# Extending the tensor-engine and scalar-engine route for the scan's input term to both channel halves, with new unit assignments and a re-ordered load queue

A Trainium2 kernel in raw Bass, reviewed for correctness before it was run.

## The reference

~~~python
import numpy as np
import jax
import jax.numpy as jnp
def _softmax(x, axis=-1):
    return jax.nn.softmax(x, axis=axis)
def _gelu(x):
    return jax.nn.gelu(x, approximate=True)
def _silu(x):
    return jax.nn.silu(x)
def _sigmoid(x):
    return jax.nn.sigmoid(x)
def _layernorm(x, axis=-1, eps=1e-05):
    m = jnp.mean(x, axis=axis, keepdims=True)
    v = jnp.var(x, axis=axis, keepdims=True)
    return (x - m) / jnp.sqrt(v + eps)
def _scatter_add(tgt, idx, src, axis=0):
    return tgt.at[idx].add(src)
def _segment_sum(src, seg, n):
    return jax.ops.segment_sum(src, seg, n)
kernel_name = 'mk_adaln_d1_jaxref_r4_d3448b'
def setup_inputs(seed: int=0):
    np.random.seed(seed)
    _w = jnp.asarray
    def _L0_attn_setup():
        import jax, jax.numpy as jnp
        import numpy as np
        D_MODEL = 256
        D_INNER = 512
        D_STATE = 16
        D_CONV = 4
        DT_RANK = 64
        BATCH = 2
        SEQ = 256
        LN_EPS = 1e-05
        def _mk_layer(key):
            k = jax.random.split(key, 5)
            return {'in_proj': jax.random.normal(k[0], (2 * D_INNER, D_MODEL)) * 0.02, 'conv_w': jax.random.normal(k[1], (D_INNER, 1, D_CONV)) * 0.2, 'conv_b': jnp.zeros((D_INNER,)), 'x_proj': jax.random.normal(k[2], (DT_RANK + 2 * D_STATE, D_INNER)) * 0.02, 'dt_w': jax.random.normal(k[3], (D_INNER, DT_RANK)) * 0.02, 'dt_b': jnp.full((D_INNER,), -4.6), 'A_log': jnp.log(jnp.tile(jnp.arange(1.0, D_STATE + 1.0), (D_INNER, 1))), 'D': jnp.ones((D_INNER,)), 'out_proj': jax.random.normal(k[4], (D_MODEL, D_INNER)) * 0.02}
        def _mamba(x, in_proj, conv_w, conv_b, x_proj, dt_w, dt_b, A_log, Dp, out_proj):
            Bb, L, _ = x.shape
            xz = jnp.einsum('bld,ed->ble', x, in_proj)
            xi, z = jnp.split(xz, 2, axis=-1)
            xc = jnp.transpose(xi, (0, 2, 1))
            xc = jax.lax.conv_general_dilated(xc, conv_w, (1,), [(D_CONV - 1, 0)], dimension_numbers=('NCH', 'OIH', 'NCH'), feature_group_count=D_INNER)
            xc = xc + conv_b[None, :, None]
            xi = jax.nn.silu(jnp.transpose(xc, (0, 2, 1)))
            dbc = jnp.einsum('bld,ed->ble', xi, x_proj)
            dt, Bm, Cm = jnp.split(dbc, [DT_RANK, DT_RANK + D_STATE], axis=-1)
            dt = jax.nn.softplus(jnp.einsum('blr,dr->bld', dt, dt_w) + dt_b)
            A = -jnp.exp(A_log)
            dA = jnp.exp(dt[..., None] * A)
            dBx = (dt * xi)[..., None] * Bm[:, :, None, :]
            def step(h, inp):
                a, bx, c = inp
                h = a * h + bx
                return (h, jnp.einsum('bds,bs->bd', h, c))
            h0 = jnp.zeros((Bb, D_INNER, D_STATE), x.dtype)
            _, ys = jax.lax.scan(step, h0, (jnp.moveaxis(dA, 1, 0), jnp.moveaxis(dBx, 1, 0), jnp.moveaxis(Cm, 1, 0)))
            y = jnp.moveaxis(ys, 0, 1) + xi * Dp
            y = y * jax.nn.silu(z)
            return jnp.einsum('ble,de->bld', y, out_proj)
        key = jax.random.key(seed)
        kx, kf, kb = jax.random.split(key, 3)
        inp = {'x': jax.random.normal(kx, (BATCH, SEQ, D_MODEL), jnp.float32)}
        for pref, kk in (('f_', kf), ('b_', kb)):
            for name, v in _mk_layer(kk).items():
                inp[pref + name] = v
        inp['ln_g'] = jnp.ones((D_MODEL,))
        inp['ln_b'] = jnp.zeros((D_MODEL,))
        return inp
    _L0_attn_in = _L0_attn_setup()
    def _L0_ffn_setup():
        import jax, jax.numpy as jnp
        import numpy as np
        D_IN, D_HID = (256, 1024)
        def _ternary(key, shape):
            return jax.random.randint(key, shape, -1, 2).astype(jnp.float32)
        def _tlin(x, w, s):
            return jnp.einsum('bsi,oi->bso', x, w) * s
        key = jax.random.key(seed)
        ks = jax.random.split(key, 12)
        inv = lambda fan: 1.0 / np.sqrt(fan).astype(np.float32)
        return {'x': jax.random.normal(ks[0], (4, 512, D_IN), dtype=jnp.float32), 'w1_w': _ternary(ks[1], (D_HID, D_IN)), 'w1_s': jax.random.uniform(ks[2], (D_HID,), dtype=jnp.float32) * inv(D_IN), 'w2_w': _ternary(ks[3], (D_HID, D_IN)), 'w2_s': jax.random.uniform(ks[4], (D_HID,), dtype=jnp.float32) * inv(D_IN), 'h1_w': _ternary(ks[5], (D_HID, D_HID)), 'h1_s': jax.random.uniform(ks[6], (D_HID,), dtype=jnp.float32) * inv(D_HID), 'h2_w': _ternary(ks[7], (D_HID, D_HID)), 'h2_s': jax.random.uniform(ks[8], (D_HID,), dtype=jnp.float32) * inv(D_HID), 'w3_w': _ternary(ks[9], (D_IN, D_HID)), 'w3_s': jax.random.uniform(ks[10], (D_IN,), dtype=jnp.float32) * inv(D_HID)}
    _L0_ffn_in = _L0_ffn_setup()
    _L0_c = _w((lambda *s: np.random.randn(*s).astype(np.float32) * 0.05)(2, 256))
    _L0_wmod = _w((lambda *s: np.random.randn(*s).astype(np.float32) * 0.05)(256, 6 * 256) * 256 ** (-0.5))
    _d = {'L0_attn_x': _L0_attn_in['x'], 'L0_attn_f_in_proj': _L0_attn_in['f_in_proj'], 'L0_attn_f_conv_w': _L0_attn_in['f_conv_w'], 'L0_attn_f_conv_b': _L0_attn_in['f_conv_b'], 'L0_attn_f_x_proj': _L0_attn_in['f_x_proj'], 'L0_attn_f_dt_w': _L0_attn_in['f_dt_w'], 'L0_attn_f_dt_b': _L0_attn_in['f_dt_b'], 'L0_attn_f_A_log': _L0_attn_in['f_A_log'], 'L0_attn_f_D': _L0_attn_in['f_D'], 'L0_attn_f_out_proj': _L0_attn_in['f_out_proj'], 'L0_attn_b_in_proj': _L0_attn_in['b_in_proj'], 'L0_attn_b_conv_w': _L0_attn_in['b_conv_w'], 'L0_attn_b_conv_b': _L0_attn_in['b_conv_b'], 'L0_attn_b_x_proj': _L0_attn_in['b_x_proj'], 'L0_attn_b_dt_w': _L0_attn_in['b_dt_w'], 'L0_attn_b_dt_b': _L0_attn_in['b_dt_b'], 'L0_attn_b_A_log': _L0_attn_in['b_A_log'], 'L0_attn_b_D': _L0_attn_in['b_D'], 'L0_attn_b_out_proj': _L0_attn_in['b_out_proj'], 'L0_attn_ln_g': _L0_attn_in['ln_g'], 'L0_attn_ln_b': _L0_attn_in['ln_b'], 'L0_ffn_w1_w': _L0_ffn_in['w1_w'], 'L0_ffn_w1_s': _L0_ffn_in['w1_s'], 'L0_ffn_w2_w': _L0_ffn_in['w2_w'], 'L0_ffn_w2_s': _L0_ffn_in['w2_s'], 'L0_ffn_h1_w': _L0_ffn_in['h1_w'], 'L0_ffn_h1_s': _L0_ffn_in['h1_s'], 'L0_ffn_h2_w': _L0_ffn_in['h2_w'], 'L0_ffn_h2_s': _L0_ffn_in['h2_s'], 'L0_ffn_w3_w': _L0_ffn_in['w3_w'], 'L0_ffn_w3_s': _L0_ffn_in['w3_s'], 'L0_c': _L0_c, 'L0_wmod': _L0_wmod}
    _x0 = _d['L0_attn_x']
    _d['L0_attn_x'] = jax.random.normal(jax.random.fold_in(jax.random.key(seed), 1), (2, 4096, 256), dtype=_x0.dtype)
    del _x0
    return _d
def reference(L0_attn_x, L0_attn_f_in_proj, L0_attn_f_conv_w, L0_attn_f_conv_b, L0_attn_f_x_proj, L0_attn_f_dt_w, L0_attn_f_dt_b, L0_attn_f_A_log, L0_attn_f_D, L0_attn_f_out_proj, L0_attn_b_in_proj, L0_attn_b_conv_w, L0_attn_b_conv_b, L0_attn_b_x_proj, L0_attn_b_dt_w, L0_attn_b_dt_b, L0_attn_b_A_log, L0_attn_b_D, L0_attn_b_out_proj, L0_attn_ln_g, L0_attn_ln_b, L0_ffn_w1_w, L0_ffn_w1_s, L0_ffn_w2_w, L0_ffn_w2_s, L0_ffn_h1_w, L0_ffn_h1_s, L0_ffn_h2_w, L0_ffn_h2_s, L0_ffn_w3_w, L0_ffn_w3_s, L0_c, L0_wmod):
    def _L0_attn_ref(x, f_in_proj, f_conv_w, f_conv_b, f_x_proj, f_dt_w, f_dt_b, f_A_log, f_D, f_out_proj, b_in_proj, b_conv_w, b_conv_b, b_x_proj, b_dt_w, b_dt_b, b_A_log, b_D, b_out_proj, ln_g, ln_b):
        import jax, jax.numpy as jnp
        import numpy as np
        D_MODEL = 256
        D_INNER = 512
        D_STATE = 16
        D_CONV = 4
        DT_RANK = 64
        BATCH = 2
        SEQ = 256
        LN_EPS = 1e-05
        def _mk_layer(key):
            k = jax.random.split(key, 5)
            return {'in_proj': jax.random.normal(k[0], (2 * D_INNER, D_MODEL)) * 0.02, 'conv_w': jax.random.normal(k[1], (D_INNER, 1, D_CONV)) * 0.2, 'conv_b': jnp.zeros((D_INNER,)), 'x_proj': jax.random.normal(k[2], (DT_RANK + 2 * D_STATE, D_INNER)) * 0.02, 'dt_w': jax.random.normal(k[3], (D_INNER, DT_RANK)) * 0.02, 'dt_b': jnp.full((D_INNER,), -4.6), 'A_log': jnp.log(jnp.tile(jnp.arange(1.0, D_STATE + 1.0), (D_INNER, 1))), 'D': jnp.ones((D_INNER,)), 'out_proj': jax.random.normal(k[4], (D_MODEL, D_INNER)) * 0.02}
        def _mamba(x, in_proj, conv_w, conv_b, x_proj, dt_w, dt_b, A_log, Dp, out_proj):
            Bb, L, _ = x.shape
            xz = jnp.einsum('bld,ed->ble', x, in_proj)
            xi, z = jnp.split(xz, 2, axis=-1)
            xc = jnp.transpose(xi, (0, 2, 1))
            xc = jax.lax.conv_general_dilated(xc, conv_w, (1,), [(D_CONV - 1, 0)], dimension_numbers=('NCH', 'OIH', 'NCH'), feature_group_count=D_INNER)
            xc = xc + conv_b[None, :, None]
            xi = jax.nn.silu(jnp.transpose(xc, (0, 2, 1)))
            dbc = jnp.einsum('bld,ed->ble', xi, x_proj)
            dt, Bm, Cm = jnp.split(dbc, [DT_RANK, DT_RANK + D_STATE], axis=-1)
            dt = jax.nn.softplus(jnp.einsum('blr,dr->bld', dt, dt_w) + dt_b)
            A = -jnp.exp(A_log)
            dA = jnp.exp(dt[..., None] * A)
            dBx = (dt * xi)[..., None] * Bm[:, :, None, :]
            def step(h, inp):
                a, bx, c = inp
                h = a * h + bx
                return (h, jnp.einsum('bds,bs->bd', h, c))
            h0 = jnp.zeros((Bb, D_INNER, D_STATE), x.dtype)
            _, ys = jax.lax.scan(step, h0, (jnp.moveaxis(dA, 1, 0), jnp.moveaxis(dBx, 1, 0), jnp.moveaxis(Cm, 1, 0)))
            y = jnp.moveaxis(ys, 0, 1) + xi * Dp
            y = y * jax.nn.silu(z)
            return jnp.einsum('ble,de->bld', y, out_proj)
        xb = x[:, ::-1, :]
        yf = jax.nn.sigmoid(_mamba(x, f_in_proj, f_conv_w, f_conv_b, f_x_proj, f_dt_w, f_dt_b, f_A_log, f_D, f_out_proj))
        yb = jax.nn.sigmoid(_mamba(xb, b_in_proj, b_conv_w, b_conv_b, b_x_proj, b_dt_w, b_dt_b, b_A_log, b_D, b_out_proj))
        d = 0.5 * (yf + yb[:, ::-1, :])
        mu = jnp.mean(d, axis=-1, keepdims=True)
        var = jnp.var(d, axis=-1, keepdims=True)
        d = (d - mu) * jax.lax.rsqrt(var + LN_EPS) * ln_g + ln_b
        return d + x
    def _L0_ffn_ref(x, w1_w, w1_s, w2_w, w2_s, h1_w, h1_s, h2_w, h2_s, w3_w, w3_s):
        import jax, jax.numpy as jnp
        import numpy as np
        D_IN, D_HID = (256, 1024)
        def _ternary(key, shape):
            return jax.random.randint(key, shape, -1, 2).astype(jnp.float32)
        def _tlin(x, w, s):
            return jnp.einsum('bsi,oi->bso', x, w) * s
        h = jax.nn.silu(_tlin(x, w1_w, w1_s)) * _tlin(x, w2_w, w2_s)
        h = jax.nn.gelu(_tlin(h, h1_w, h1_s), approximate=False)
        h = jax.nn.gelu(_tlin(h, h2_w, h2_s), approximate=False)
        return _tlin(h, w3_w, w3_s)
    x = L0_attn_x
    mod = (_silu(L0_c) @ L0_wmod).reshape(L0_c.shape[0], 6, 1, -1)
    sa, ca, ga, sb, cb, gb = (mod[:, 0], mod[:, 1], mod[:, 2], mod[:, 3], mod[:, 4], mod[:, 5])
    ga = (2 * (ga >= 0) - 1) * jnp.maximum(jnp.abs(ga), 0.25)
    gb = (2 * (gb >= 0) - 1) * jnp.maximum(jnp.abs(gb), 0.25)
    h = _layernorm(x, axis=-1) * (1 + ca) + sa
    x = x + ga * _L0_attn_ref(h, L0_attn_f_in_proj, L0_attn_f_conv_w, L0_attn_f_conv_b, L0_attn_f_x_proj, L0_attn_f_dt_w, L0_attn_f_dt_b, L0_attn_f_A_log, L0_attn_f_D, L0_attn_f_out_proj, L0_attn_b_in_proj, L0_attn_b_conv_w, L0_attn_b_conv_b, L0_attn_b_x_proj, L0_attn_b_dt_w, L0_attn_b_dt_b, L0_attn_b_A_log, L0_attn_b_D, L0_attn_b_out_proj, L0_attn_ln_g, L0_attn_ln_b)
    h = _layernorm(x, axis=-1) * (1 + cb) + sb
    x = x + gb * _L0_ffn_ref(h, L0_ffn_w1_w, L0_ffn_w1_s, L0_ffn_w2_w, L0_ffn_w2_s, L0_ffn_h1_w, L0_ffn_h1_s, L0_ffn_h2_w, L0_ffn_h2_s, L0_ffn_w3_w, L0_ffn_w3_s)
    return x
_drawn_inputs = setup_inputs
def setup_inputs(seed=0):
    import zlib
    import numpy as np
    out = dict(_drawn_inputs(seed))
    spreads = {'L0_attn_f_conv_b': (0.0, 0.1),
     'L0_attn_f_dt_b': (-4.599999904632568, 0.2),
     'L0_attn_f_D': (1.0, 0.2),
     'L0_attn_b_conv_b': (0.0, 0.1),
     'L0_attn_b_dt_b': (-4.599999904632568, 0.2),
     'L0_attn_b_D': (1.0, 0.2),
     'L0_attn_ln_g': (1.0, 0.2),
     'L0_attn_ln_b': (0.0, 0.1)}
    factors = {}
    for name, (base, spread) in spreads.items():
        noise = np.random.default_rng([zlib.crc32(name.encode()), seed]).standard_normal(out[name].shape)
        drawn = base * np.exp(spread * noise) if base else spread * noise
        out[name] = jnp.asarray(drawn.astype(out[name].dtype))
    for name, factor in factors.items():
        out[name] = (out[name] * factor).astype(out[name].dtype)
    return out
~~~

## The kernel before

This version passed the check below.

Parts that the change does not touch are left out, as marked.

~~~python
from contextlib import ExitStack
import concourse.bass as bass
from concourse import mybir
F32 = mybir.dt.float32
F32R = mybir.dt.float32r
BF16 = mybir.dt.bfloat16
I32 = mybir.dt.int32
ALU = mybir.AluOpType
ACT = mybir.ActivationFunctionType
P = 128
BATCH, SEQ, DM = 2, 4096, 256
DI, DS, DCONV, DTR, DH = 512, 16, 4, 64, 1024
LNK = 7
T = 512
NC = SEQ // T
NCH = BATCH * NC
NPASS = 2
NALL = NPASS * NCH
TS = T // P
KM = DM // P
KI = DI // P
KH = DH // P
HALO = DCONV - 1
B0 = DTR
STEPS = DS * KI
EPS = 1e-5
COL_CW, COL_CB, COL_DTB, COL_D, COL_A = 0, 16, 20, 24, 28
NCOL = COL_A + KI * DS
NU = 2 * DS
J_LN, J_X, J_CONV, J_B, J_DT, J_Z = (0, 1), (2, 3, 4, 5), (6, 7, 8, 9), 10, (11, 12, 13, 14), (15, 16, 17, 18)
J_Y, J_OUT, J_C = (19, 20, 21, 22), (23, 24), 25
J_UT = (26, 27)
AT = {J_LN: (0, 2), J_X: (1, 3, 9, 10), J_CONV: (13, 16, 20, 23), J_DT: (32, 35, 44, 49), J_Z: (51, 52, 56, 58),
      J_Y: (45, 60, 14, 17), J_OUT: (31, 40), J_UT: (25, 26)}
AT_LN, AT_X, AT_CONV, AT_DT, AT_Z, AT_Y, AT_OUT, AT_UT = (AT[j] for j in (J_LN, J_X, J_CONV, J_DT, J_Z, J_Y, J_OUT, J_UT))
AT_B, AT_C = 28, 36
NFB = 2
BANK = (0, 1, 0, 1, 0, 1, 0, 1, 0, 1, 1, 1, 1, 0, 1, 0, 1, 0, 1, 1, 0, 1, 0, 0, 0, 0, 0, 0)
START = {J_B: AT_B, J_C: AT_C, **{j: g for jobs, gs in AT.items() for j, g in zip(jobs, gs)}}
FIRST_Z = (56, 58, 51, 37)
FIRST_START = {**START, **dict(zip(J_Z, FIRST_Z))}
AT_ROWS = (16, 21, 26, 30, 32, 37, 41)
R_MOD, R_BANK = 3, 1
TAIL = (J_Y[2], J_Y[3], *J_OUT)
MID = (J_Y[0], J_Y[1], *J_UT)
FRONT = tuple(j for j in START if j not in TAIL and j not in MID)
NDA = 3
NH, NDBX = 8, 4
W_LAG, T_LAG = 4, 5
P_UNITS = (2, 3, 5, 9, 13, 15, 16, 19, 20, 22, 23, 27)
A_UNITS = (19, 22, 25, 28, 31)
NA = len(A_UNITS)
B_UNITS = tuple(k for k in range(NU) if k not in A_UNITS)
NBU = len(B_UNITS)
AT_US = (-5, -4, -3, -2)
D_UNITS = tuple(k for k in range(NU) if k not in P_UNITS)
ND, NP = len(D_UNITS), len(P_UNITS)
ACT_LAG, DVE_LAG = 3, 2
EVAC = (44, 12)
AT_XI, AT_ZS = (24, 31), (24, 31)
AT_XN = 17
AT_EXP = (51, 56)
AT_LNP = (51, 58)
NORM_STAT, NORM_AGGR, RSTD_S = 4, 5, 8
AT_XD = (13, 16, 18, 21)
ADD_S = (29, 0)
U_S = (30, 10)
BP = 4
NB = NU // BP
SINIT = 2
FFN_WEIGHTS = ("w1T", "w2T", "h1T", "h2T", "w3T")
PIECE, HALF = 2 * DH, DH
NPIECE = sum(k * n for k, n in ((DM, DH), (DM, DH), (DH, DH), (DH, DH), (DH, DM))) // (P * PIECE)
PBUF = (0, 1, 2, 3, 4, 5, 0, 1, 2, 3, 0)
P_HELD = tuple(max((k for k in range(n) if PBUF[k] == PBUF[n]), default=None) for n in range(NPIECE))
CAST_AT = (4, 7, 9, 13, 17, 22, 30, 35, 38, 40, 43)
SUM_AT = (10, 10, 18, 18, 27, 28, 33, 36, 41, 43, 48)
XN1_AT, A_AT = 28, 50
SA, CA, GA, SB_, CB_, GB = range(6)
RAW_ROWS = 128
class Chunk:
# ... lines 82 to 102 left out
    def time(self, reverse):
        k = self.d // BATCH
        return (self.c * -1) + (NC - 1 - k) if reverse else self.c + k
def wait(eng, sem, value):
    if not (isinstance(value, int) and value <= 0):
        eng.wait_ge(sem, value)
def adaln_mamba_ffn(nc, a, out, yb_dram, yf_dram, xn_dram, b_dram, w_raw):
# ... lines 110 to 114 left out
    with ExitStack() as ctx:
        def sem(name):
            return ctx.enter_context(nc.semaphore(name))
        def sbuf(c, name, shape, dt=F32):
            return c.enter_context(nc.sbuf_tensor(name, shape, dt))
        bank = [ctx.enter_context(nc.psum_tensor(f"bank{i}", [P, T], F32)) for i in range(8)]
# ... lines 121 to 144 left out
        S = {n: sem(n) for n in SEM_NAMES}
        J = Join(S, x1, base, jx, jy, xn2, gain, norm_c, stat2, mvj, mv2)
        c_dram = nc.dram_tensor("c_dram", (BATCH, DS, T), F32, kind="Internal").ap()
# ... lines 148 to 150 left out
SEM_NAMES = [
# ... lines 152 to 159 left out
class Join:
    FJN, FLN = 10, 5
# ... lines 162 to 217 left out
    def norm(self, dve, ch, step, xn_free):
        S, q, x1, mv, stat = self.S, ch.batch, self.x1, self.mv, self.stat
        if step == 0:
            dve.wait_ge(S["join"], ch.at(self.FJN, self.FJN))
            dve.sem_inc(S["go"], 1)
            wait(dve, S["ln2"], ch.at(self.FLN, -1))
            for s in range(TS):
                ins = dve.bn_stats(stat[:, s, :], x1[:, q, s, :])
# ... lines 226 to 248 left out
class Gains:
    BRANCH, FFN = 13, 8
# ... lines 251 to 279 left out
def mamba(nc, a, bank, ident, cols, mod, gain, norm_c, fcol, any_odd, passes, w1, w2, J, x_v, yb_v, yf_v, xn_v, b_dram,
          c_dram, w_raw, S):
    FB, DA, CB, YB = bank[0:2], bank[2:5], bank[5], bank[6:8]
    fill, drain = [S[f"fill{i}"] for i in range(NFB)], [S[f"drain{i}"] for i in range(NFB)]
    b_in, c_in = (S["b_in0"], S["b_in1"]), (S["c_in0"], S["c_in1"])
    PASS = ("b_", "f_")
    HW = 2 * P
    with ExitStack() as c:
        def sb(name, shape):
            return c.enter_context(nc.sbuf_tensor(f"m_{name}", shape, F32))
# ... lines 290 to 309 left out
        one_r = c.enter_context(nc.sbuf_tensor("m_one_r", [P, 1], BF16))
# ... lines 311 to 323 left out
        def flip(ch):
            return slice(None, None, -1) if rev(ch) else slice(None)
        def has(ch, k):
            return ch.number() is None or 0 <= ch.number() + k < NALL
        def job(ch, i):
            b = BANK[i]
            def count(jobs):
                return sum(BANK[k] == b for k in jobs)
            def before(jobs, start=START):
                return sum(BANK[k] == b and start[k] < start[i] for k in jobs)
            nf, nm, nt = count(FRONT), count(MID), count(TAIL)
# ... lines 335 to 357 left out
        def wait_free(eng, ch, i):
            b, k = job(ch, i)
            wait(eng, drain[b], k)
        def schedule(eng, body, flush, prologue):
            prologue(Chunk(0, 0, 0))
            for n in range(NALL):
                body(Chunk(n // NCH, n % NCH // BATCH, n % BATCH))
            flush(Chunk(NPASS - 1, NC - 1, 1))
        def norms(ch, k):
            return has(ch, k) and ch.go(k).ps == 0
        def unit(ch, k):
# ... lines 369 to 404 left out
        def _(sp):
# ... lines 406 to 411 left out
            def load_x(ch):
                if rev(ch):
                    wait(sp, S["ln"], ch.at(LNK, 0))
                    sp.dma_start(xy[:, :, :], x_v[ch.batch, ch.time(True)]).then_inc(S["x_in"], 16)
                    return
                wait_filled(sp, ch.go(-1), J_LN[1])
                if ch.opens():
                    sp.sem_inc(S["go"], 1)
                    sp.wait_ge(S["xn_out"], 16 * NCH)
                sp.sem_inc(S["go"], 1)
                sp.dma_start(xn[:, :, :], xn_v[ch.batch, ch.time(False)]).then_inc(S["xn_in"], 16)
            def store_xn(ch):
                sp.wait_ge(S["ln"], ch.at(LNK, 7))
                sp.dma_start(xn_v[ch.batch, ch.time(True)], xn[:, :, :]).then_inc(S["xn_out"], 16)
            def store_b(ch):
                wait_drained(sp, ch, J_B)
                sp.dma_start(b_dram[ch.batch], dbB[B0:B0 + DS, :]).then_inc(S["b_st"], 16)
                sp.dma_start(c_dram[ch.batch], dbB[B0 + DS:B0 + 2 * DS, :]).then_inc(S["b_st"], 16)
            def load_b(ch, j):
                wait(sp, S["dbx"], ch.at(NBU, made(BP * (j - 1))))
                if j == 0:
                    sp.sem_inc(S["go"], 1)
                    sp.wait_ge(S["b_st"], ch.at(32, 32))
                s = BP * j % DS
                sp.dma_start(Bs[:, j % 2, :, :], b_dram[ch.batch, s:s + BP, :].partition_broadcast(P)
                             ).then_inc(b_in[j % 2], 16)
            def load_c(ch, n):
                i = ch.at(NP, n)
                wait(sp, S["weigh_p"], i - 1)
                if n == 0:
                    sp.sem_inc(S["go"], 1)
# ... lines 443 to 445 left out
            def store_y(ch):
                wait_drained(sp, ch, J_OUT[0])
                sp.sem_inc(S["go"], 1)
                wait_drained(sp, ch, J_OUT[1])
                y_v = yb_v if rev(ch) else yf_v
                sp.dma_start(y_v[ch.batch, ch.time(rev(ch))], ysb[:, :, :]).then_inc(S["y_out"], 16)
# ... lines 452 to 478 left out
                    sp.sem_inc(S["go"], 1)
                    load_b(ch, j)
            def load_ffn(ch):
                wait_filled(sp, ch, J_Z[-2])
                sp.sem_inc(S["go"], 1)
                wait_filled(sp, ch, J_Z[-1])
                sp.sem_inc(S["go"], 1)
                sp.wait_ge(S["dbx"], ch.at(NBU, 0))
                sp.sem_inc(S["go"], 1)
                sp.wait_ge(S["da"], ch.at(STEPS, 0))
                for k in range(KM):
                    for j in range(3):
                        sp.dma_start(wm(k, j), a["wmod"][k * P:(k + 1) * P, j * T:(j + 1) * T]).then_inc(S["wm2_in"], 16)
                for i, name in enumerate(("ln_g", "ln_b", "w3_s")):
                    sp.dma_start(lng[:, i, :], a[name].partition_broadcast(P)).then_inc(S["lng_in"], 16)
                J.load_base(sp, (0, 0), xn_v, x_v)
                sp.wait_ge(S["y_out"], ch.at(16, -16))
                J.load_y(sp, (0, 0), yf_v, yb_v)
                sp.wait_ge(S["w_raw"], 16 * sum(w.shape[0] // RAW_ROWS for w in w_raw.values()))
                for dst, name, sem in ((w1, "w1T", "w1_in"), (w2, "w2T", "w2_in")):
                    sp.dma_start(dst[:, :, :].bitcast(F32), w_raw[name].rearrange("(k p) n -> p k n", p=P)
                                 ).then_inc(S[sem], 16)
            def body(ch):
                if ch.last():
                    wait_filled(sp, ch, J_Z[-1])
                    load_front(1)
                if ch.ps == 1 and ch.number() == NCH + 1:
                    wait_filled(sp, ch.go(-2), J_OUT[1])
                    load_out(1)
                load_c(ch, 0)
                load_c(ch, 1)
                if has(ch, 2):
                    load_x(ch.go(2))
                if not has(ch, 1):
                    load_ffn(ch)
                load_b(ch, 2)
                load_c(ch, 2)
                load_b(ch, 3)
                load_c(ch, 3)
                load_c(ch, 4)
                load_b(ch, 4)
                load_c(ch, 5)
                load_b(ch, 5)
                load_c(ch, 6)
                if norms(ch, 2):
                    store_xn(ch.go(2))
                load_c(ch, 7)
                load_b(ch, 6)
                if has(ch, 1):
                    store_b(ch.go(1))
                load_c(ch, 8)
                load_c(ch, 9)
                load_b(ch, 7)
                load_c(ch, 10)
                if has(ch, -1):
                    store_y(ch.go(-1))
                load_c(ch, 11)
                if has(ch, 1):
                    load_b(ch.go(1), 0)
                    load_b(ch.go(1), 1)
            def flush(ch):
                store_y(ch)
            schedule(sp, body, flush, prologue)
        @block.tensor
        def _(pe):
            def turn(i, src, ch):
                wait_free(pe, ch, i)
                for s in range(TS):
                    mm = pe.transpose(FB[BANK[i]][:, s * P:(s + 1) * P], src(s), ident[:, :])
                mm.then_inc(fill[BANK[i]], 1)
            def part(ch, i, k, kn, lhsT, rhs, rows=P):
                if k == 0:
                    wait_free(pe, ch, i)
                mm = pe.matmul(FB[BANK[i]][0:rows, :], lhsT, rhs, start=(k == 0), stop=(k == kn - 1))
                if k == kn - 1:
                    mm.then_inc(fill[BANK[i]], 1)
            def front(ch, g):
                q = ch.batch
                for k in range(KM):
                    if g == AT_LN[k]:
                        if k == 0:
                            if rev(ch):
                                pe.wait_ge(S["ln"], ch.at(LNK, 7))
                            else:
                                pe.wait_ge(S["xn_in"], ch.local(16, 16))
                        turn(J_LN[k], lambda s: xn[:, s, k * P:(k + 1) * P], ch)
                for m in range(KI):
                    k = g - AT_X[m]
                    if 0 <= k < KM:
                        if m == 0:
                            if ch.opens() and ch.batch == 0 and k == 0:
                                pe.wait_ge(S["w_in"], 48 * (ch.ps + 1))
                            wait_drained(pe, ch, J_LN[k])
                        part(ch, J_X[m], k, KM, w_in[:, k, m * P:(m + 1) * P], hT[:, k, :])
                    k = g - AT_CONV[m]
                    if 0 <= k < DCONV:
                        if k == 0:
# ... lines 576 to 579 left out
                            if BANK[J_X[m]] != BANK[J_CONV[m]]:
                                wait_drained(pe, ch, J_X[m])
                        o = HALO - k if rev(ch) else k
                        part(ch, J_CONV[m], k, DCONV, diag[:, m * DCONV + k, :], xpre[:, m, o:o + T])
                    if g == AT_DT[m]:
                        if m == 0:
                            wait_drained(pe, ch, J_B)
                        part(ch, J_DT[m], 0, 1, w_dt[:, m * P:(m + 1) * P], dbB[0:DTR, :])
                    k = g - (FIRST_Z if ch.first() else AT_Z)[m]
                    if 0 <= k < KM:
                        part(ch, J_Z[m], k, KM, w_in[:, k, (KI + m) * P:(KI + m + 1) * P], hT[:, k, :])
                    if g == AT_B + m:
                        pe.wait_ge(S["xi"], ch.at(2, m // 2 + 1))
                        part(ch, J_B, m, KI, w_x[:, m, :], xi[:, m, :], B0 + 2 * DS)
                if g == AT_C:
                    rows = B0 + 2 * DS
                    wait_drained(pe, ch, J_B)
                    wait_free(pe, ch, J_C)
                    for t in range(TS):
                        mm = pe.transpose(FB[BANK[J_C]][:, t * rows:(t + 1) * rows], dbB[0:rows, t * P:(t + 1) * P],
                                          ident[0:rows, 0:rows])
                    mm.then_inc(fill[BANK[J_C]], 1)
            def turn_y(ch, g, m):
                if g == AT_Y[m]:
                    half = m // 2
                    if m % 2 == 0:
                        pe.wait_ge(S["y_evac"], ch.at(4, 2 * half + 2))
                    o = m % 2 * P
                    turn(J_Y[m], lambda s: acc[:, s, o:o + P], ch)
            def turn_u(ch, g, m):
                if g == AT_UT[m]:
                    if m == 0:
                        pe.wait_ge(S["u_ready"], ch.at(2, 2))
                    turn(J_UT[m], lambda s: u[ch.batch][:, 2 + m, s * P:(s + 1) * P], ch)
            def fill_a(ch, g):
                for i, k in enumerate(A_UNITS):
                    m = g - (2 * k - 2)
                    if not 0 <= m < 2:
                        continue
                    n, tile = ch.at(NA, i), ch.at(STEPS, 2 * k + m)
                    if m == 0:
                        pe.wait_ge(S["u_scaled"], n + 1)
                    pe.wait_ge(S["scan"], tile - NDA + 1)
                    for s in range(TS):
                        mm = pe.transpose(DA[tile % NDA][:, s * P:(s + 1) * P], uB[:, s, m * P:(m + 1) * P], ident[:, :])
                    mm.then_inc(S["a_fill"], 1)
            def tail(ch, g):
                q = ch.batch
                for m in (2, 3):
                    turn_y(ch, g, m)
                for i in range(2):
                    r = g - AT_OUT[i]
                    if 0 <= r < 4:
                        if r == 0:
                            if i == 0:
                                if ch.opens() and ch.batch == 0:
                                    pe.wait_ge(S["w_out"], 16 * (ch.ps + 1))
                                wait_drained(pe, ch, J_Y[2])
                            wait_free(pe, ch, J_OUT[i])
                        s = 2 * i + r // 2
                        for k in (0, 1) if r % 2 == 0 else (2, 3):
                            mm = pe.matmul(FB[BANK[J_OUT[i]]][:, (r // 2) * DM:(r // 2 + 1) * DM], z[:, q, k, s * P:(s + 1) * P],
                                           w_out[:, k, :], start=(k == 0), stop=(k == KI - 1))
                        if r == 3:
                            mm.then_inc(fill[BANK[J_OUT[i]]], 1)
            def spread_c(ch, k):
                if k not in D_UNITS:
                    return
                n = weighed(k)
                if n == 0:
                    wait_drained(pe, ch, J_C)
                wait(pe, S["weigh_d"], ch.at(ND, n))
                s = DS + k % DS
                for t in range(TS):
# ... lines 654 to 656 left out
            def turn_h(ch, k, b):
                s = k % DS
                if b == 0:
                    if s == 0:
                        wait(pe, S["y_evac"], ch.at(4, 2 * (k // DS)))
                    if k in P_UNITS:
                        pe.wait_ge(S["weigh_p"], ch.at(NP, weighed(k) + 1))
# ... lines 664 to 672 left out
                if b == 1:
                    mm.then_inc(S["turned"], 1)
            def turn_skip(ch, half):
                pe.wait_ge(S["skip"], ch.at(KI, 2 * half + 2))
# ... lines 677 to 763 left out
        def _(act):
            def front(ch, g):
                q = ch.batch
                cv = cols[:, ch.ps, :]
                for half in range(2):
                    m = 2 * half
                    o = u[q][:, m:m + 2, :]
                    if g == AT_EXP[half]:
                        if half == 0:
                            act.preload_act_table_set("natural_log_exp_and_others")
                        for i in (m, m + 1):
                            wait_drained(act, ch, J_DT[i])
                        act.activation(o, o, ACT.Exp, scale=-1.0).then_inc(S["sp_exp"], 1)
                    if g == AT_LNP[half]:
# ... lines 778 to 780 left out
                for k in range(KM):
                    if g == AT_LN[k]:
                        if ch.first() and k == 0:
                            act.wait_ge(S["mod"], 2)
                            act.sem_inc(S["go"], 1)
                        wait_filled(act, ch, J_LN[k])
                        act.activation(hT[:, k, :], FB[BANK[J_LN[k]]][:, :], ACT.Identity, bias=mod[:, k, q:q + 1],
                                       scale=mod[:, 2 + k, q:q + 1]).then_inc(drain[BANK[J_LN[k]]], 1)
                lo = 0 if rev(ch) else HALO
                for m in range(KI):
                    if g == AT_X[m] + KM - 1:
                        if m == 0:
                            wait(act, S["halo"], ch.at(2, -2))
                            act.wait_ge(S["init"], SINIT)
                            act.copy(xpre[:, :, T:] if rev(ch) else xpre[:, :, 0:HALO],
                                     no_halo[:, :, :] if ch.opens() else halo[:, q, :, :]).then_inc(S["halo"], 1)
                        wait_filled(act, ch, J_X[m])
                        act.copy(xpre[:, m, lo:lo + T], FB[BANK[J_X[m]]][:, :]).then_inc(drain[BANK[J_X[m]]], 1)
                        if m == KI - 1:
                            for i in (KI - 2, KI - 1):
                                wait_drained(act, ch, J_X[i])
                            act.wait_ge(S["halo"], ch.at(2, 1))
                            act.copy(halo[:, q, :, :], xpre[:, :, 0:HALO] if rev(ch) else xpre[:, :, T:]
                                     ).then_inc(S["halo"], 1)
                    if g == AT_CONV[m] + DCONV - 1:
                        wait_filled(act, ch, J_CONV[m])
                        b = BANK[J_CONV[m]]
                        act.activation(u[q][:, m, :], FB[b][:, :], ACT.Identity,
                                       bias=cv[:, COL_CB + m:COL_CB + m + 1]).then_inc(drain[b], 1)
                    if g == (FIRST_Z if ch.first() else AT_Z)[m] + KM - 1:
                        wait_filled(act, ch, J_Z[m])
                        b = BANK[J_Z[m]]
                        act.copy(z[:, q, m, :], FB[b][:, :]).then_inc(drain[b], 1)
                if g == AT_B + KI - 1:
                    wait(act, S["b_st"], ch.at(32, 0))
                    rows = B0 + 2 * DS
                    wait_filled(act, ch, J_B)
                    act.copy(dbB[0:rows, :], FB[BANK[J_B]][0:rows, :]).then_inc(drain[BANK[J_B]], 1)
                if g == AT_C:
                    rows = B0 + 2 * DS
                    wait(act, S["c_fill"], ch.at(ND, -ND))
                    wait_filled(act, ch, J_C)
                    turned = FB[BANK[J_C]][:, 0:TS * rows].rearrange("p (t s) -> p t s", s=rows)
                    act.copy(Ct[:, q, :, :], turned[:, :, B0:]).then_inc(drain[BANK[J_C]], 1)
                for m in range(KI):
                    if g == AT_DT[m]:
                        wait_filled(act, ch, J_DT[m])
                        bias = cv[:, COL_DTB + m:COL_DTB + m + 1]
                        b = BANK[J_DT[m]]
                        act.activation(u[q][:, m, :], FB[b][:, :], ACT.Abs, bias=bias)
                        act.activation(dt[q][:, m, :], FB[b][:, :], ACT.Relu, bias=bias).then_inc(drain[b], 1)
            def xi_silu(ch, g):
                for half in range(2):
                    if g == AT_XI[half]:
                        if half == 0:
                            wait(act, S["u_ready"], ch.at(2, 0))
                        m = 2 * half
                        for i in (m, m + 1):
                            wait_drained(act, ch, J_CONV[i])
                        act.activation(xi[:, m:m + 2, :], u[ch.batch][:, m:m + 2, :], ACT.Silu).then_inc(S["xi"], 1)
            def scale_skip(ch, g):
                for m in range(KI):
                    if g == AT_XD[m]:
                        if m == 0:
                            act.wait_ge(S["xi"], ch.at(2, 2))
                            act.sem_inc(S["go"], 1)
                            wait(act, S["y_turned"], ch.at(2, 0))
                        col = COL_D + m
                        act.activation(xD[:, m, :], xi[:, m, :], ACT.Copy, scale=cols[:, ch.ps, col:col + 1]
# ... lines 850 to 855 left out
            def z_silu(ch, g):
                for half in range(2):
                    if g == AT_ZS[half]:
                        m = 2 * half
                        for i in (m, m + 1):
                            wait_drained(act, ch, J_Z[i])
                        o = z[:, ch.batch, m:m + 2, :]
                        act.activation(o, o, ACT.Silu).then_inc(S["z"], 1)
            def evacuate(ch, half):
                before = (ch, 0) if half else (ch.go(-1), 2) if has(ch, -1) else None
                if before:
                    wait_filled(act, before[0], J_Y[before[1]])
                    act.sem_inc(S["go"], 1)
                    wait_filled(act, before[0], J_Y[before[1] + 1])
                    act.sem_inc(S["go"], 1)
                act.wait_ge(S["y_turned"], ch.at(2, half + 1))
                for b in range(2):
                    act.copy(acc[:, 2 * b:2 * b + 2, :], YB[b][:, :].rearrange("p (t n) -> p t n", t=2)
                             ).then_inc(S["y_evac"], 1)
            def tail(ch, g):
                for i in range(2):
                    if g == AT_OUT[i] + 3 + ACT_LAG:
                        if i == 0:
                            wait(act, S["y_out"], ch.at(16, 0))
                        wait_filled(act, ch, J_OUT[i])
                        b = BANK[J_OUT[i]]
                        act.activation(ysb[:, 2 * i:2 * i + 2, :], FB[b][:, :].rearrange("p (s n) -> p s n", s=2),
                                       ACT.Tanh, scale=0.5).then_inc(drain[b], 1)
            def norm_x(ch):
                wait(act, S["xn_out"], ch.at(16, 0))
                if not ch.first():
                    act.sem_inc(S["go"], 1)
                    wait_filled(act, ch.go(-1), J_LN[1])
                    act.sem_inc(S["go"], 1)
                act.wait_ge(S["ln"], ch.at(LNK, 6))
                for s in range(TS):
                    ins = act.activation(xn[:, s, :], xy[:, s, :], ACT.Identity, scale=mv[:, s, 3:4], bias=mv[:, s, 5:6])
                ins.then_inc(S["ln"], 1)
            def decay(ch, k):
                j, m = divmod(k, 2)
                half, s = divmod(j, DS)
                if s == 0 and m == 0:
                    if ch.first() and half == 0:
                        act.wait_ge(S["a_cols"], 3)
                        act.sem_inc(S["go"], 1)
                    act.wait_ge(S["dt_done"], ch.at(2, half + 1))
                if j in A_UNITS:
                    if m == 0:
                        act.wait_ge(S["turned"], ch.at(NU, j - NH + 1))
                    out = h[:, j % NH, m, :]
                else:
                    wait(act, S["scan"], ch.at(STEPS, k - NDA + 1))
                    out = DA[ch.at(STEPS, k) % NDA][:, :]
                m += 2 * half
                col = COL_A + m * DS + s
                act.activation(out, dt[ch.batch][:, m, :], ACT.Exp, scale=cols[:, ch.ps, col:col + 1]
                               ).then_inc(S["da"], 1)
            def keep_uT(ch, k):
                for m in range(2):
                    if k == AT_UT[m] + ACT_LAG:
                        wait_filled(act, ch, J_UT[m])
                        b = BANK[J_UT[m]]
                        act.copy(uT[:, :, m * P:(m + 1) * P], FB[b][:, :].rearrange("p (t n) -> p t n", n=P)
                                 ).then_inc(drain[b], 1)
            def scale_u(ch, g):
                for i, k in enumerate(A_UNITS):
                    for t in range(TS):
                        if g != 2 * k + AT_US[t]:
                            continue
                        n = ch.at(NA, i)
                        if t == 0:
                            if i == 0:
                                wait_drained(act, ch, J_UT[0])
                                act.sem_inc(S["go"], 1)
                                wait_drained(act, ch, J_UT[1])
                                act.sem_inc(S["go"], 1)
                                wait_drained(act, ch, J_C)
                                act.sem_inc(S["go"], 1)
                            wait(act, S["a_fill"], 2 * n)
                        ins = act.activation(uB[:, t, :], uT[:, t, :], ACT.Copy,
                                             scale=Ct[:, ch.batch, t, k % DS:k % DS + 1])
                        if t == TS - 1:
                            ins.then_inc(S["u_scaled"], 1)
            def rows(g):
                for e, at in enumerate(AT_ROWS):
                    if g != at + KM - 1 + ACT_LAG:
                        continue
                    act.wait_ge(fill[R_BANK], row_job(e) + 1)
                    bk = FB[R_BANK]
                    if e == R_MOD:
                        for o, plus in ((6, 0.0), (8, 1.0)):
                            ins = act.activation(mod[:, o:o + 2, :], bk[:, 2 * o:2 * o + 4].rearrange(
                                "p (j b) -> p j b", b=BATCH), ACT.Identity, bias=plus)
                    else:
                        b, j = divmod(e, R_MOD + 1)
                        for part in (2 * j, 2 * j + 1):
                            if part in (SA, CA, GA, GB):
                                o = part % 2 * DM
                                ins = act.copy(gain_rows(gain, b, part), bk[:, o:o + DM])
                    ins.then_inc(drain[R_BANK], 1)
            copies = [(w_raw[name][r:r + RAW_ROWS], a[name][r:r + RAW_ROWS]) for name in w_raw
                      for r in range(0, a[name].shape[0], RAW_ROWS)]
            def body(ch):
                for k in range(STEPS):
                    decay(ch, k)
                    if ch.first() and k % 2 == 0 and k // 2 < len(copies):
                        act.dma_start(*copies[k // 2]).then_inc(S["w_raw"], 16)
                    if k == EVAC[1] and has(ch, -1):
                        evacuate(ch.go(-1), 1)
# ... lines 965 to 983 left out
            def round_piece(n):
                act.wait_ge(S[f"p_in{PBUF[n]}"], 16 * (sum(b == PBUF[n] for b in PBUF[:n]) + 1))
                for i in (2 * n, 2 * n + 1):
                    act.sem_inc(S["go"], 1)
                    wait(act, S["p_ne"], i + 1 - NDBX)
                    act.copy(rounded(i), half_piece(i)).then_inc(S["p_cast"], 1)
            def prologue(ch):
# ... lines 991 to 1013 left out
        def _(pool):
# ... lines 1015 to 1023 left out
            def add_dt(ch, half):
                q = ch.batch
                m = slice(2 * half, 2 * half + 2)
                for i in (2 * half, 2 * half + 1):
                    wait_drained(pool, ch, J_DT[i])
                    pool.sem_inc(S["go"], 1)
                pool.wait_ge(S["sp_ln"], ch.at(2, half + 1))
                pool.tensor_tensor(dt[q][:, m, :], dt[q][:, m, :], u[q][:, m, :], ALU.add).then_inc(S["dt_done"], 1)
            def make_u(ch, half):
                q = ch.batch
                m = slice(2 * half, 2 * half + 2)
                pool.wait_ge(S["dt_done"], ch.at(2, half + 1))
                pool.tensor_tensor(u[q][:, m, :], dt[q][:, m, :], xi[:, m, :], ALU.mult).then_inc(S["u_ready"], 1)
            def weigh_b(ch, k):
                if k not in B_UNITS:
# ... lines 1039 to 1044 left out
                if s == 0:
                    pool.wait_ge(S["u_ready"], ch.at(2, half + 1))
                if ch.first() and k < NDBX:
                    pool.sem_inc(S["go"], 1)
# ... lines 1049 to 1055 left out
            def weigh_c(ch, k):
# ... lines 1057 to 1059 left out
                pool.wait_ge(c_in[i % 2], 16 * (i // 2) + 16)
                pool.wait_ge(S["save"], ch.at(DS, k // 2 + 1))
                o = h[:, k % NH, :, :]
                pool.tensor_tensor(o, o, Cs[:, i % 2, :].unsqueeze(1).broadcast_to((P, 2, T)), ALU.mult
                                   ).then_inc(S["weigh_p"], 1)
            def make_diag(k):
                if k == 0:
                    wait_drained(pool, Chunk(0, NC - 1, 1), J_CONV[-1])
                    pool.sem_inc(S["go"], 1)
                for i in range(DCONV * k, DCONV * k + DCONV):
# ... lines 1070 to 1116 left out
        def _(dve):
            def norm(ch, slot):
                if slot == NORM_STAT:
                    dve.wait_ge(S["x_in"], ch.at(16, 16))
                    wait(dve, S["ln"], ch.at(LNK, 0))
                    for s in range(TS):
                        ins = dve.bn_stats(stat[:, s, :], xy[:, s, :])
# ... lines 1124 to 1130 left out
            def gate(ch, g, m):
                q = ch.batch
                if g == AT_Y[m] + DVE_LAG:
                    dve.wait_ge(S["z"], ch.at(2, m // 2 + 1))
                    wait_filled(dve, ch, J_Y[m])
                    dve.tensor_tensor(z[:, q, m, :], FB[BANK[J_Y[m]]][:, :], z[:, q, m, :], ALU.mult
                                      ).then_inc(drain[BANK[J_Y[m]]], 1)
            def scan(ch, k, m):
                q = ch.batch
                i = 2 * k + m
                if m == 0:
                    wait(dve, S["turned"], ch.at(NU, k - NH + 1))
                    if k in B_UNITS:
                        dve.wait_ge(S["dbx"], dbx_ring(ch, k) + 1)
# ... lines 1145 to 1151 left out
                if k in A_UNITS:
                    dve.wait_ge(S["a_fill"], ch.at(2 * NA, 2 * A_UNITS.index(k) + m + 1))
                    decays, share = o, da
                else:
                    decays, share = da, dBx[:, dbx_ring(ch, k) % NDBX, m, flip(ch)]
                dve.tensor_tensor_scan(o, decays, share, initial, ALU.mult, ALU.add).then_inc(S["scan"], 1)
            def weigh_c(ch, k):
                if k not in D_UNITS:
                    return
                dve.wait_ge(S["save"], ch.at(DS, k // 2 + 1))
                dve.wait_ge(S["c_fill"], ch.at(ND, weighed(k) + 1))
                o = h[:, k % NH, :, :]
# ... lines 1164 to 1228 left out
def ffn(nc, a, sem, sbuf, bank, ident, mod, gain, fcol, any_odd, w1, w2, hT, ot, J, w_raw, SM, x_v, xn_v, yb_v, yf_v, out_v):
    F_12, F_H1, F_LN, F_H2, F_3 = 0, 2 * KH, 3 * KH, 3 * KH + KM, 4 * KH + KM
    FJOBS = F_3 + 2
    X_12, X_H1, X_LN, X_H2 = 0, KH, 2 * KH, 2 * KH + KM
    XTILES = 3 * KH + KM
    NBK = 6
    XR = 2
    FLN, FJN = J.FLN, J.FJN
    with ExitStack() as c:
# ... lines 1238 to 1247 left out
        S = {n: c.enter_context(nc.semaphore("f_" + n)) for n in
# ... lines 1249 to 1273 left out
        def wait_free(eng, ch, i):
            b, k = job(ch, i)
            wait(eng, drain[b], k)
        def schedule(eng, body):
            for n in range(NCH):
                body(Chunk(0, n // BATCH, n % BATCH))
        @block.sync
        def _(sp):
            def load_base(ch):
                wait(sp, S["join"], ch.at(FJN, 0))
                J.load_base(sp, (ch.batch, ch.time(False)), xn_v, x_v)
            def load_y(ch):
# ... lines 1286 to 1484 left out
def kernel(**inputs):
# ... lines 1486 to 1507 left out
    for name, v in arrays.items():
        v = np.ascontiguousarray(v)
        feeds[f"in_{name}"] = v
        aps[name] = nc.dram_tensor(f"in_{name}", v.shape, mybir.dt.from_np(v.dtype), kind="ExternalInput").ap()
    shape = (BATCH, SEQ, DM)
    out = nc.dram_tensor("out", shape, F32, kind="ExternalOutput").ap()
    yb = nc.dram_tensor("yb_dram", shape, F32, kind="Internal").ap()
    x1 = nc.dram_tensor("x1_dram", shape, F32, kind="Internal").ap()
    xn = nc.dram_tensor("xn_dram", shape, F32, kind="Internal").ap()
    b = nc.dram_tensor("b_dram", (BATCH, DS, T), F32, kind="Internal").ap()
    w_raw = {n: nc.dram_tensor(f"raw_{n}", aps[n].shape, F32, kind="Internal").ap()
# ... lines 1519 to 1523 left out
~~~

## The change

The scan's input term for a unit is made either by GpSimd, from a broadcast row of B, or by ScalarE and TensorE, which scale the time-major copy of `u` by a column of B and transpose it back into a `DA` bank. The change opens the second route to the first channel half: two new transpose jobs `J_UZ` fill `uT` early in a chunk, and `J_UT` refills it for the second half. `A_UNITS` grows from five to eight and `P_UNITS` from twelve to fourteen, taking shares off GpSimd and C-weighting off VectorE. The sync queue's loads and stores are re-ordered to match.

~~~diff
--- before.py
+++ after.py
@@ -29,27 +29,30 @@
 NU = 2 * DS
 J_LN, J_X, J_CONV, J_B, J_DT, J_Z = (0, 1), (2, 3, 4, 5), (6, 7, 8, 9), 10, (11, 12, 13, 14), (15, 16, 17, 18)
 J_Y, J_OUT, J_C = (19, 20, 21, 22), (23, 24), 25
 J_UT = (26, 27)
+J_UZ = (28, 29)
 AT = {J_LN: (0, 2), J_X: (1, 3, 9, 10), J_CONV: (13, 16, 20, 23), J_DT: (32, 35, 44, 49), J_Z: (51, 52, 56, 58),
-      J_Y: (45, 60, 14, 17), J_OUT: (31, 40), J_UT: (25, 26)}
-AT_LN, AT_X, AT_CONV, AT_DT, AT_Z, AT_Y, AT_OUT, AT_UT = (AT[j] for j in (J_LN, J_X, J_CONV, J_DT, J_Z, J_Y, J_OUT, J_UT))
+      J_Y: (45, 60, 14, 17), J_OUT: (31, 40), J_UT: (25, 26), J_UZ: (5, 7)}
+AT_LN, AT_X, AT_CONV, AT_DT, AT_Z, AT_Y, AT_OUT, AT_UT, AT_UZ = (
+    AT[j] for j in (J_LN, J_X, J_CONV, J_DT, J_Z, J_Y, J_OUT, J_UT, J_UZ))
+TURNS = ((J_UZ, AT_UZ), (J_UT, AT_UT))
 AT_B, AT_C = 28, 36
 NFB = 2
-BANK = (0, 1, 0, 1, 0, 1, 0, 1, 0, 1, 1, 1, 1, 0, 1, 0, 1, 0, 1, 1, 0, 1, 0, 0, 0, 0, 0, 0)
+BANK = (0, 1, 0, 1, 0, 1, 0, 1, 0, 1, 1, 1, 1, 0, 1, 0, 1, 0, 1, 1, 0, 1, 0, 0, 0, 0, 0, 0, 0, 0)
 START = {J_B: AT_B, J_C: AT_C, **{j: g for jobs, gs in AT.items() for j, g in zip(jobs, gs)}}
 FIRST_Z = (56, 58, 51, 37)
 FIRST_START = {**START, **dict(zip(J_Z, FIRST_Z))}
 AT_ROWS = (16, 21, 26, 30, 32, 37, 41)
 R_MOD, R_BANK = 3, 1
 TAIL = (J_Y[2], J_Y[3], *J_OUT)
-MID = (J_Y[0], J_Y[1], *J_UT)
+MID = (J_Y[0], J_Y[1], *J_UT, *J_UZ)
 FRONT = tuple(j for j in START if j not in TAIL and j not in MID)
 NDA = 3
 NH, NDBX = 8, 4
 W_LAG, T_LAG = 4, 5
-P_UNITS = (2, 3, 5, 9, 13, 15, 16, 19, 20, 22, 23, 27)
-A_UNITS = (19, 22, 25, 28, 31)
+P_UNITS = (1, 4, 5, 7, 9, 11, 13, 16, 17, 20, 21, 23, 27, 29)
+A_UNITS = (8, 11, 14, 18, 21, 24, 27, 30)
 NA = len(A_UNITS)
 B_UNITS = tuple(k for k in range(NU) if k not in A_UNITS)
 NBU = len(B_UNITS)
 AT_US = (-5, -4, -3, -2)
@@ -505,37 +508,40 @@
                 if ch.ps == 1 and ch.number() == NCH + 1:
                     wait_filled(sp, ch.go(-2), J_OUT[1])
                     load_out(1)
                 load_c(ch, 0)
-                load_c(ch, 1)
                 if has(ch, 2):
                     load_x(ch.go(2))
                 if not has(ch, 1):
                     load_ffn(ch)
+                load_c(ch, 1)
                 load_b(ch, 2)
                 load_c(ch, 2)
                 load_b(ch, 3)
                 load_c(ch, 3)
                 load_c(ch, 4)
+                if norms(ch, 2):
+                    store_xn(ch.go(2))
                 load_b(ch, 4)
                 load_c(ch, 5)
-                load_b(ch, 5)
                 load_c(ch, 6)
-                if norms(ch, 2):
-                    store_xn(ch.go(2))
-                load_c(ch, 7)
-                load_b(ch, 6)
                 if has(ch, 1):
                     store_b(ch.go(1))
+                load_b(ch, 5)
+                load_c(ch, 7)
                 load_c(ch, 8)
+                load_b(ch, 6)
                 load_c(ch, 9)
-                load_b(ch, 7)
                 load_c(ch, 10)
                 if has(ch, -1):
                     store_y(ch.go(-1))
+                load_b(ch, 7)
                 load_c(ch, 11)
+                load_c(ch, 12)
                 if has(ch, 1):
                     load_b(ch.go(1), 0)
+                load_c(ch, 13)
+                if has(ch, 1):
                     load_b(ch.go(1), 1)
             def flush(ch):
                 store_y(ch)
             schedule(sp, body, flush, prologue)
@@ -606,12 +612,13 @@
                         pe.wait_ge(S["y_evac"], ch.at(4, 2 * half + 2))
                     o = m % 2 * P
                     turn(J_Y[m], lambda s: acc[:, s, o:o + P], ch)
             def turn_u(ch, g, m):
-                if g == AT_UT[m]:
-                    if m == 0:
-                        pe.wait_ge(S["u_ready"], ch.at(2, 2))
-                    turn(J_UT[m], lambda s: u[ch.batch][:, 2 + m, s * P:(s + 1) * P], ch)
+                for half, (jobs, at) in enumerate(TURNS):
+                    if g == at[m]:
+                        if m == 0:
+                            pe.wait_ge(S["u_ready"], ch.at(2, half + 1))
+                        turn(jobs[m], lambda s: u[ch.batch][:, 2 * half + m, s * P:(s + 1) * P], ch)
             def fill_a(ch, g):
                 for i, k in enumerate(A_UNITS):
                     m = g - (2 * k - 2)
                     if not 0 <= m < 2:
@@ -900,9 +907,9 @@
                         act.sem_inc(S["go"], 1)
                     act.wait_ge(S["dt_done"], ch.at(2, half + 1))
                 if j in A_UNITS:
                     if m == 0:
-                        act.wait_ge(S["turned"], ch.at(NU, j - NH + 1))
+                        wait(act, S["turned"], ch.at(NU, j - NH + 1))
                     out = h[:, j % NH, m, :]
                 else:
                     wait(act, S["scan"], ch.at(STEPS, k - NDA + 1))
                     out = DA[ch.at(STEPS, k) % NDA][:, :]
@@ -910,12 +917,14 @@
                 col = COL_A + m * DS + s
                 act.activation(out, dt[ch.batch][:, m, :], ACT.Exp, scale=cols[:, ch.ps, col:col + 1]
                                ).then_inc(S["da"], 1)
             def keep_uT(ch, k):
-                for m in range(2):
-                    if k == AT_UT[m] + ACT_LAG:
-                        wait_filled(act, ch, J_UT[m])
-                        b = BANK[J_UT[m]]
+                for jobs, at in TURNS:
+                    for m in range(2):
+                        if k != at[m] + ACT_LAG:
+                            continue
+                        wait_filled(act, ch, jobs[m])
+                        b = BANK[jobs[m]]
                         act.copy(uT[:, :, m * P:(m + 1) * P], FB[b][:, :].rearrange("p (t n) -> p t n", n=P)
                                  ).then_inc(drain[b], 1)
             def scale_u(ch, g):
                 for i, k in enumerate(A_UNITS):
@@ -924,14 +933,14 @@
                             continue
                         n = ch.at(NA, i)
                         if t == 0:
                             if i == 0:
-                                wait_drained(act, ch, J_UT[0])
-                                act.sem_inc(S["go"], 1)
-                                wait_drained(act, ch, J_UT[1])
-                                act.sem_inc(S["go"], 1)
                                 wait_drained(act, ch, J_C)
                                 act.sem_inc(S["go"], 1)
+                            if i == 0 or A_UNITS[i - 1] // DS < k // DS:
+                                for j in TURNS[k // DS][0]:
+                                    wait_drained(act, ch, j)
+                                    act.sem_inc(S["go"], 1)
                             wait(act, S["a_fill"], 2 * n)
                         ins = act.activation(uB[:, t, :], uT[:, t, :], ACT.Copy,
                                              scale=Ct[:, ch.batch, t, k % DS:k % DS + 1])
                         if t == TS - 1:
~~~

## The check

The check is the build for the chip, then a run in the instruction-level simulator with its race detector on. The run must end, and the outputs must be finite and agree with the reference within bounds. The ways it can end:

A. it passes
B. a data race: two accesses to the same memory (SBUF, PSUM or DRAM) that nothing orders, a PSUM bank conflict among them
C. a semaphore race: a wait that different increments can meet, or an increment or clear that is not ordered with a wait and can change what the wait sees
D. deadlock or hang: instructions wait on each other for ever, whether the build finds the cycle, the simulator stops, or the run times out
E. NaN or inf turns up in an output or on the way
F. wrong values: finite, but they differ from the reference by more than the check allows
G. a read of memory that was never written or still holds another tile's data, or an access out of bounds
H. the build refuses the kernel: no space, an operand or instruction that the hardware rules do not allow, or a check of the builder such as low-precision accumulation
I. the chip stops the program with an error

## The review, before the run

**`uT`, used twice per chunk (least trusted).**
- `keep_uT` writes it at ACT steps 8 and 10 (`J_UZ`), then at 28 and 29 (`J_UT`). Unit 8 reads it at steps 11–14 and unit 14 at 23–26. Unit 18 first reads the second half at step 31.
- Read after write is closed. `for j in TURNS[k // DS][0]: wait_drained(act, ch, j)` runs at i = 0 and again at unit 18, where 14//16 < 18//16.
- Across chunks, PE's `fill_a` for unit 30 waits `u_scaled` before PE issues the next `J_UZ`, whose fill ACT awaits.
- Inside a chunk, the step-28 overwrite follows unit 14's step-26 read on the same in-order engine. PE issues `J_UT[0]` at g=25, before its `u_scaled` wait for unit 14 at g=26, so that fill does not prove the read finished.
- In most chunks `J_UT[0]` also waits for `J_CONV[2]`, drained at ACT step 26. The last chunk has no such front job.
- What remains is a write after a read in one engine's program order. The later ACTIVATE cannot write ahead of the earlier one's reads, but a detector that wants a semaphore there would object.

**FB bank 0.**
- The order becomes LN0@0, X0@1, UZ0@5, UZ1@7, X2@9, CONV0@13.
- ACT drains at 3, 5, 8, 10, 13, 19, the same order as the fills.
- `MID` and `START` include the new jobs and `BANK` has 30 entries, so the visible counting helpers see them. The remainder of `job` is not shown.
- No accumulation is open in bank 0 at g=5 or 7, because X0 ends at g=2.

**`u` source.** `u_ready` reaches 2d+1 from `make_u` half 0, at Pool slot 30 of the previous body. `ch.at(2, half + 1)` is therefore right for both halves. ACT overwrites `u[q]` a body later, behind these transposes.

**`h` as decay buffer.** The smallest A unit is 8 = NH, so `j - NH + 1` is at least 1 and `wait` never skips. Unit 8 waits for unit 0 to be turned, and unit 24 for unit 16. PE turns unit 16 near g=42, after ACT's evacuation at step 44; ACT needs it at step 48. No cycle.

**`DA` and `uB`.** `fill_a` waits `scan >= tile - NDA + 1`. ACT's next use of the bank waits for that tile's scan. `uB` reuse waits `a_fill >= 2*n`, with n = 8d+i and two increments per unit.

**PE against ACT.** Unit 14's fill at g=26 may sit behind `J_UT[1]`, which needs ACT step 28. ACT first needs tile 28 at step 31. The g=7 and g=9 waits need only ACT steps 8 and 10.

**dBx ring.** `NBU` is 24. Units 0–3 remain B units, so the `k < NDBX` first-use guard still covers every slot. Units 0 and 16 remain B units for the `u_ready` wait. The old list already had an A unit at a B-group start (28), so 8 and 24 are not a new kind of case.

**SP queue.**
- There are fourteen `load_c` calls for fourteen P units, and `load_b` covers 2–7 plus 0 and 1 of the next chunk.
- `store_b` now sits after `load_c(6)` and waits for ACT step 34. That needs B groups up to 3 and C rows up to unit 9, all issued earlier.
- `store_y` waits for ACT step 46, which needs shares through unit 21; group 6 is already queued.
- `load_c(13)` waits for unit 23 weighed, at Pool slot 27, and is used at slot 1 of the next body.
- `store_xn` waits for ACT step 17, and group 4 is not needed by then.
- `load_c(1)` waits for all of the previous chunk's `weigh_p` before `store_b` rewrites `c_dram`. `load_b(2)` does the same for `b_dram`.

**Values.** `Ct[..., k % DS]` is B for either half, and `2 * half + m` picks the right tiles. Shapes and dtypes are unchanged.

Chances: A 0.59, B 0.26, C 0.02, D 0.07, E 0.01, F 0.02, G 0.01, H 0.01, I 0.01.

Forecast: A.

## The result

The version failed with a data race.

~~~text
RaceCondition: Single-core race (core 0)
WRITE(m_uT) without proper synchronization with prior op READ(m_uT) which is Activation instruction #5156, but this WRITE is only synchronized with Activation instructions through #5155.
Prior Instruction I-32479 : ACT Activation out=[dt.float32@m_uB_set+256:[[1024, 128], [1, 256]]] in=[dt.float32@m_uT_set+256:[[1024, 128], [1, 256]], 0, dt.float32@m_Ct_set+174:[[256, 128], [1, 1]], 0] func=ActivationFunctionType.Copy 
Current Instruction I-32498 : ACT TensorCopy wait:S[fill0]>=537 out=[dt.float32@m_uT_set:[[1024, 128], [256, 4], [1, 128]]] in=[dt.float32@bank0_set:[[512, 128], [1, 512]]]  update:S[drain0]++1
~~~

## The repair

A later version passed the same check. Against the failing version:

~~~diff
--- before.py
+++ after.py
@@ -912,23 +912,26 @@
                     out = h[:, j % NH, m, :]
                 else:
                     wait(act, S["scan"], ch.at(STEPS, k - NDA + 1))
                     out = DA[ch.at(STEPS, k) % NDA][:, :]
                 m += 2 * half
                 col = COL_A + m * DS + s
                 act.activation(out, dt[ch.batch][:, m, :], ACT.Exp, scale=cols[:, ch.ps, col:col + 1]
                                ).then_inc(S["da"], 1)
             def keep_uT(ch, k):
-                for jobs, at in TURNS:
+                for half, (jobs, at) in enumerate(TURNS):
                     for m in range(2):
                         if k != at[m] + ACT_LAG:
                             continue
                         wait_filled(act, ch, jobs[m])
+                        if m == 0:
+                            act.sem_inc(S["go"], 1)
+                            wait(act, S["u_scaled"], ch.at(NA, sum(k < half * DS for k in A_UNITS)))
                         b = BANK[jobs[m]]
                         act.copy(uT[:, :, m * P:(m + 1) * P], FB[b][:, :].rearrange("p (t n) -> p t n", n=P)
                                  ).then_inc(drain[b], 1)
             def scale_u(ch, g):
                 for i, k in enumerate(A_UNITS):
                     for t in range(TS):
                         if g != 2 * k + AT_US[t]:
                             continue
                         n = ch.at(NA, i)
~~~

## Which parts matter

Each of these was run through the same check:

- only the part of the repair at lines 921 to 921 (from `for jobs, at in TURNS:`) of the failing version: failed with a data race, as before

## Why

The race is on `uT`, between two instructions of the same engine. ACT reads `uT` in `scale_u` for unit 14, then overwrites it in `keep_uT` with the copy for `J_UT[0]`. Before the change `uT` was filled once per chunk. The change makes `J_UZ` fill it for half 0 and `J_UT` refill it for half 1, and adds no wait between the last half-0 read and the refill.

**Which trip.** The read takes its scale at `m_Ct_set+174`. With 32 columns for each of four row blocks and two batches, 174 = 128 + 32 + 14: batch 1, t = 1, column 14. `k % DS` is 14 for units 14 and 30.

The write waits for `fill0` >= 537. Bank 0 takes nine FRONT, five MID and three TAIL fills per chunk. Before the last of the 32 bodies that makes 32·9 + 31·5 + 30·3 = 533. In that body come `J_UZ[0]` (534), `J_UZ[1]` (535), the previous chunk's `J_Y[3]` (536) and `J_UT[0]` (537). So the write refills the last chunk's `uT`, and the read is that chunk's unit 14. Unit 30's reads come later in that body.

**What ordered the write.** Unit 14 is scaled at ACT steps 23 to 26 (`2 * k + AT_US[t]`), with t = 1 at step 24. The copy stands at step 25 + `ACT_LAG` = 28.

- PE issues `J_UT[0]` at g = 25 and waits for unit 14's `u_scaled` only at g = 26, in `fill_a`. The fill therefore vouches for unit 11 at most.
- In other bodies `J_UT[0]` also waits for bank 0's `J_CONV[2]`, which ACT drains. The last body has no next chunk's front.
- At step 27 `decay` waits for `scan` up to `k - NDA + 1` = 25 scans, that is through tile 24. That scan needs `decay` 24, which opens step 24.

Instruction #5155 is then most likely `decay` 24, just before the t = 1 read, #5156. This fits "only synchronized with Activation instructions through #5155". The identification is an inference, because the `da` wait in `scan` and part of ACT's loop are left out.

**The repair.** The added lines under `if m == 0:` remove the race. `wait(act, S["u_scaled"], ch.at(NA, sum(k < half * DS for k in A_UNITS)))` asks, for half 1, for units 8, 11 and 14 of this chunk: 8·31 + 3 = 251 in the last body. `u_scaled` is raised by the t = `TS - 1` activation, the last of the four reads. ACT has already issued it at step 26, so waiting for its own increment cannot deadlock. The m = 1 copy follows the same wait.

The `go` increment stands between two waits, as elsewhere in the kernel; no run shows it alone. The `enumerate` line only supplies `half`. Run alone, it failed as before.

For half 0 the wait asks for 8d, every unit of the earlier chunks. `fill_a` for unit 30 already makes PE wait for that before the next `J_UZ`, so this half looks redundant (not run).

The repair cures the missing order by waiting for the actual reads; it does not hide the accesses from the check. The printed code does not show where the `J_CONV[2]` drain stands against the t = 3 read within a step in the earlier bodies. The message names only the last body.

## On a chip

Harm on a chip is unlikely but not excluded: the Trainium skill's page "ScalarE: Activation LUTs" gives back-to-back ACTIVATEs an overlap of about 93 ns, and by the code the activations of `decay` 27 and 28 lie between unit 14's last read and the copy. No measurement of a write after a read on this engine is shown, so this rests on inference.

## The review in hindsight

The review named the cause and chose another letter. It found the pair (unit 14's reads, the step-28 overwrite), saw that PE issues `J_UT[0]` before its `u_scaled` wait, and saw that the last chunk lacks the `J_CONV[2]` job.

It then wrote: "The later ACTIVATE cannot write ahead of the earlier one's reads, but a detector that wants a semaphore there would object." The check runs with a race detector, so the second half of that sentence was the one that counted. No line was quoted to close the suspicion, yet A kept 0.59 against 0.26 for B.

The code gave a hint. ACT waits on work of its own elsewhere: `act.wait_ge(S["halo"], ch.at(2, 1))` on a semaphore that only ACT is seen to raise, and `wait_drained(act, ch, J_DT[i])` before the in-place Exp. Program order on ACT is not taken as enough there. Counting the step-27 `scan` wait would have put the covered part at `decay` 24, short of unit 14's reads at steps 24 to 26.

The rest of its `uT` trace held up: the order across chunks through unit 30's `u_scaled` wait agrees with the result.

## What to carry to other kernels

When a buffer that was filled once per trip is filled twice, find for each refill the wait that covers the last read of the earlier contents, even if reader and writer sit on the same engine. Here the check did not accept ACT's program order as that proof. Trace the edge trips on their own: here the flagged write is in the last body, where the next chunk's jobs, and the waits they bring, are absent.
